# A change to a kernel

A Trainium2 kernel in Tile. Each change is traced through the code before it is run; then its result is given, and at the end why.

## The reference

~~~python
import numpy as np
import jax
import jax.numpy as jnp
def _softmax(x, axis=-1):
    return jax.nn.softmax(x, axis=axis)
def _gelu(x):
    return jax.nn.gelu(x, approximate=True)
def _silu(x):
    return jax.nn.silu(x)
def _sigmoid(x):
    return jax.nn.sigmoid(x)
def _layernorm(x, axis=-1, eps=1e-05):
    m = jnp.mean(x, axis=axis, keepdims=True)
    v = jnp.var(x, axis=axis, keepdims=True)
    return (x - m) / jnp.sqrt(v + eps)
def _scatter_add(tgt, idx, src, axis=0):
    return tgt.at[idx].add(src)
def _segment_sum(src, seg, n):
    return jax.ops.segment_sum(src, seg, n)
kernel_name = 'mk_prb_d1_jaxref_r2_e63069'
def setup_inputs(seed: int=0):
    np.random.seed(seed)
    _w = jnp.asarray
    def _L0_attn_setup():
        import jax, jax.numpy as jnp
        import numpy as np
        B, N, DM, H = (1, 1024, 512, 16)
        CURV = 1.0
        key = jax.random.key(seed)
        ks = jax.random.split(key, 5)
        s = 1.0 / np.sqrt(DM)
        x = jax.random.normal(ks[0], (B, N, DM), dtype=jnp.float32)
        Wq = jax.random.uniform(ks[1], (DM, DM), jnp.float32, -s, s)
        Wk = jax.random.uniform(ks[2], (DM, DM), jnp.float32, -s, s)
        Wv = jax.random.uniform(ks[3], (DM, DM), jnp.float32, -s, s)
        Wo = jax.random.uniform(ks[4], (DM, DM), jnp.float32, -s, s)
        return {'x': x, 'Wq': Wq, 'Wk': Wk, 'Wv': Wv, 'Wo': Wo}
    _L0_attn_in = _L0_attn_setup()
    def _L0_ffn_setup():
        import jax, jax.numpy as jnp
        import numpy as np
        INT4_QMAX = 7.0
        def simulate_quantize_int4(w):
            scale = jnp.max(jnp.abs(w)) / INT4_QMAX
            q = jnp.clip(jnp.round(w / scale), -8.0, 7.0)
            return q * scale
        key = jax.random.key(seed)
        k_x, k_w, k_bias, k_a, k_b = jax.random.split(key, 5)
        d_in, features, rank = (512, 512, 16)
        x = jax.random.normal(k_x, (4, 4096, d_in), dtype=jnp.float32)
        kernel = jax.random.normal(k_w, (d_in, features), dtype=jnp.float32)
        bias = jax.random.normal(k_bias, (features,), dtype=jnp.float32)
        a = jax.random.normal(k_a, (d_in, rank), dtype=jnp.float32) * (1.0 / np.sqrt(d_in))
        b = jax.random.normal(k_b, (rank, features), dtype=jnp.float32) * 0.01
        return {'x': x, 'kernel': kernel, 'bias': bias, 'a': a, 'b': b}
    _L0_ffn_in = _L0_ffn_setup()
    _d = {'L0_attn_x': _L0_attn_in['x'], 'L0_attn_Wq': _L0_attn_in['Wq'], 'L0_attn_Wk': _L0_attn_in['Wk'], 'L0_attn_Wv': _L0_attn_in['Wv'], 'L0_attn_Wo': _L0_attn_in['Wo'], 'L0_ffn_kernel': _L0_ffn_in['kernel'], 'L0_ffn_bias': _L0_ffn_in['bias'], 'L0_ffn_a': _L0_ffn_in['a'], 'L0_ffn_b': _L0_ffn_in['b']}
    _x0 = _d['L0_attn_x']
    _d['L0_attn_x'] = jax.random.normal(jax.random.fold_in(jax.random.key(seed), 1), (8, 1024, 512), dtype=_x0.dtype)
    del _x0
    return _d
def reference(L0_attn_x, L0_attn_Wq, L0_attn_Wk, L0_attn_Wv, L0_attn_Wo, L0_ffn_kernel, L0_ffn_bias, L0_ffn_a, L0_ffn_b):
    def _L0_attn_ref(x, Wq, Wk, Wv, Wo):
        import jax, jax.numpy as jnp
        import numpy as np
        B, N, DM, H = (1, 1024, 512, 16)
        CURV = 1.0
        b, n, d = x.shape
        hd = d // H
        def split_heads(t):
            return t.reshape(b, n, H, hd).transpose(0, 2, 1, 3)
        q = split_heads(x @ Wq.T)
        k = split_heads(x @ Wk.T)
        v = split_heads(x @ Wv.T)
        q_norm_sq = jnp.sum(q * q, axis=-1, keepdims=True)
        k_norm_sq = jnp.sum(k * k, axis=-1)[:, :, None, :]
        qk = jnp.einsum('bhnd,bhmd->bhnm', q, k)
        diff_sq = jnp.maximum(q_norm_sq + k_norm_sq - 2.0 * qk, 0.0)
        denom = jnp.maximum((1.0 - CURV * q_norm_sq) * (1.0 - CURV * k_norm_sq), 1e-06)
        cosh_arg = jnp.maximum(1.0 + 2.0 * CURV * diff_sq / denom, 1.0)
        distance = jnp.where(cosh_arg > 1.0, jnp.arccosh(jnp.maximum(cosh_arg, 1.0 + 1e-12)), 0.0)
        attn = jax.nn.softmax(-distance, axis=-1)
        out = jnp.einsum('bhnm,bhmd->bhnd', attn, v)
        out = out.transpose(0, 2, 1, 3).reshape(b, n, d)
        return out @ Wo.T
    def _L0_ffn_ref(x, kernel, bias, a, b):
        import jax, jax.numpy as jnp
        import numpy as np
        INT4_QMAX = 7.0
        def simulate_quantize_int4(w):
            scale = jnp.max(jnp.abs(w)) / INT4_QMAX
            q = jnp.clip(jnp.round(w / scale), -8.0, 7.0)
            return q * scale
        w = simulate_quantize_int4(kernel)
        y = jnp.einsum('bsd,df->bsf', x, w) + bias
        lora = jnp.einsum('bsr,rf->bsf', jnp.einsum('bsd,dr->bsr', x, a), b)
        return y + lora
    x = L0_attn_x
    xn = _layernorm(x, axis=-1)
    x = x + _L0_attn_ref(xn, L0_attn_Wq, L0_attn_Wk, L0_attn_Wv, L0_attn_Wo) + _L0_ffn_ref(xn, L0_ffn_kernel, L0_ffn_bias, L0_ffn_a, L0_ffn_b)
    return x
_drawn_inputs = setup_inputs
def setup_inputs(seed=0):
    import zlib
    import numpy as np
    out = dict(_drawn_inputs(seed))
    spreads = {}
    factors = {'L0_attn_Wq': 8.0,
     'L0_attn_Wk': 8.0,
     'L0_attn_Wv': 8.0,
     'L0_attn_Wo': 8.0,
     'L0_ffn_a': 8.0,
     'L0_ffn_b': 8.0}
    for name, (base, spread) in spreads.items():
        noise = np.random.default_rng([zlib.crc32(name.encode()), seed]).standard_normal(out[name].shape)
        drawn = base * np.exp(spread * noise) if base else spread * noise
        out[name] = jnp.asarray(drawn.astype(out[name].dtype))
    for name, factor in factors.items():
        out[name] = (out[name] * factor).astype(out[name].dtype)
    return out
~~~

## The kernel

This version passes the check below. Parts that the changes do not touch are left out, as marked.

~~~python
import math
from collections import deque
import concourse.bass as bass
import concourse.tile as tile
from concourse import mybir
from concourse._compat import with_exitstack
from concourse.masks import make_identity
F32 = mybir.dt.float32
I32 = mybir.dt.int32
F32R = mybir.dt.float32r
AF = mybir.ActivationFunctionType
ALU = mybir.AluOpType
AX = mybir.AxisListType
P = 128
HD = 32
N = 1024
HALF = 512
KT = 8
D = 512
DC = 4
LN_EPS = 1e-5
ROUND = 12582912.0
SQRT_SET = 3
LN_EXP_SET = 6
TINY = 1e-15
DENOM_MIN = 1e-6
V_SHIFT = 16
# ... lines 28 to 36 stand in the diff
def load_act_set(nc, which):
    nc.scalar.add_instruction(
        mybir.InstLoadActFuncSet(
            name=nc.get_next_instruction_name(),
            engine=mybir.EngineType.Activation,
            ins=[],
# ... lines 43 to 46 left out
class Fast:
    def __init__(self, ctx, tc, x, WqT, WkT, WvT, WoT, Wf, bias, laT, lb, out, least):
        self.tc, self.nc = tc, tc.nc
        self.x, self.out, self.least = x, out, least
        self.W = dict(q=WqT, k=WkT, v=WvT, o=WoT, f=Wf)
        self.bias, self.laT, self.lb = bias, laT, lb
        self.B = x.shape[0] // N
        self.const = ctx.enter_context(tc.tile_pool(name="const", bufs=1))
        self.pool = ctx.enter_context(tc.tile_pool(name="work", bufs=1))
        self.dram = ctx.enter_context(tc.tile_pool(name="dram", bufs=2, space=bass.MemoryType.DRAM))
        self.ps = ctx.enter_context(tc.tile_pool(name="ps", bufs=1, space=bass.MemoryType.PSUM))
        self.uid = 0
        self.events = {}
        self.now = -200
        self.prologue = True
        self.flip = 0
        self.stalls = 0
    def t(self, shape, tag, bufs=1, pool=None):
        self.uid += 1
        return (pool or self.pool).tile(shape, F32, tag=tag, name=f"{tag}_{self.uid}", bufs=bufs)
    def m(self, shape):
# ... lines 68 to 79 stand in the diff
        self.after(step - self.now, f, *args)
    def dma(self, steps, dst, src):
        self.after(steps, lambda: self.nc.sync.dma_start(dst, src))
    def setup(self):
        nc = self.nc
        self.ident = self.const.tile([P, P], F32, tag="ident", name="ident")
        make_identity(nc, self.ident)
        self.head_sum = self.const.tile([P, HD], F32, tag="head_sum", name="head_sum")
        nc.gpsimd.memset(self.head_sum, 0.0)
        for h in range(4):
            nc.gpsimd.memset(self.head_sum[h * HD : (h + 1) * HD, 8 * h : 8 * h + 1], 1.0)
        self.ones = self.const.tile([P, P], F32, tag="ones", name="ones")
        nc.gpsimd.memset(self.ones, 1.0)
# ... lines 93 to 106 left out
    def split_weight(self, which, scratch, layout):
# ... lines 108 to 110 left out
        src = self.W[which].rearrange("(c p) o -> p c o", p=P)
# ... lines 112 to 117 left out
        for i, part in enumerate((hi, w)):
            layout(scratch, i, part)
    def quantise(self, wf):
# ... lines 121 to 127 left out
        row = self.m([1, P])
# ... lines 129 to 148 left out
    def weights_qk(self):
        nc, dram = self.nc, self.dram
        self.wqk_d = dram.tile([DC, P, 2, 2, DC, P], F32, tag="wqk_d", name="wqk_d", bufs=1)
        for i, which in enumerate("qk"):
            def layout(d, j, part, i=i):
                for g in range(DC):
                    nc.sync.dma_start(d[g, :, i, j, :, :], part[:, :, g * P : (g + 1) * P])
            self.split_weight(which, self.wqk_d, layout)
    def weights_v(self):
        nc, dram = self.nc, self.dram
        self.wv_d = dram.tile([2, P, 2, DC, 2 * P], F32, tag="wv_d", name="wv_d", bufs=1)
        def layout(d, j, part):
            for h in range(2):
                nc.sync.dma_start(d[h, :, j, :, :], part[:, :, h * 2 * P : (h + 1) * 2 * P])
        self.split_weight("v", self.wv_d, layout)
    def weights_big(self):
        nc, dram = self.nc, self.dram
        self.big_d = {}
        for which in "fo":
            self.big_d[which] = dram.tile([P, 2, DC, D], F32, tag=f"w{which}_d", name=f"w{which}_d", bufs=1)
            def layout(d, j, part):
# ... lines 170 to 190 stand in the diff
    def passes(self, po, lhs, rhs, last=True):
        nc = self.nc
        n = 0
        for c in range(DC):
            for i, j in ((0, 0), (0, 1), (1, 0)):
                nc.tensor.matmul(po, r_(lhs(i, c)), r_(rhs(j, c)), start=(n == 0), stop=(last and n == 11))
# ... lines 197 to 203 stand in the diff
    @staticmethod
    def tokens(ap, b, t):
        r0 = b * N + t * P
# ... lines 207 to 220 stand in the diff
        self.nc.scalar.activation(rs, ve, AF.Sqrt)
# ... lines 222 to 228 stand in the diff
        nc.vector.tensor_scalar(nt, nt, -0.5, 1.5, ALU.mult, ALU.add)
# ... lines 230 to 236 stand in the diff
            self.after(3 + k, self.ln_stats, b, k)
# ... lines 238 to 246 stand in the diff
            self.xnT = self.t([P, 2, DC, N], "xnT")
        xnT = self.xnT
        xt = self.xin.pop((b, t))
        ptr = self.m([P, DC * P])
# ... lines 251 to 260 stand in the diff
        nc.scalar.copy(r_(hi), src)
        nc.vector.tensor_tensor(r_(lo), src, hi, ALU.subtract)
    def project_item(self, b, g, w, hf):
        nc = self.nc
        while self.chains < b * DC + g:
            yield None
# ... lines 267 to 284 stand in the diff
        pn = self.m([P, HALF])
        for hf in range(2):
            for w in range(2):
                q = w * 2 + hf
                nc.tensor.matmul(
                    pn[q * HD : (q + 1) * HD, :],
                    self.head_sum,
                    self.sq[w][:, hf * HALF : (hf + 1) * HALF],
                    start=True,
# ... lines 294 to 300 stand in the diff
    def norm_rows(self, st):
        nq = self.dram.tile([2, 4, 2, HALF], F32, tag="nq", name=f"nq_{self.now}", bufs=2)
        for w in range(2):
            src = st["n2"][w * 64 : (w + 1) * 64 : 8, :]
            self.nc.sync.dma_start(nq[w].rearrange("h f j -> f h j"), src)
        st["box"] = self.t([64, 7, P], "w", W)
        nt = st["nt"] = st["box"][:, 0, :]
        self.nc.sync.dma_start(nt, nq.rearrange("w h f (s j) -> (w h f s) j", j=P))
        self.after(3, self.norms, st)
    def norms(self, st):
        nc = self.nc
        nt = st["nt"]
        nc.vector.tensor_tensor(self.norm_min, self.norm_min, nt, ALU.min)
# ... lines 314 to 328 left out
    def spread(self, st):
        nc = self.nc
        nb = self.dram.tile([2, 2, 4, N], F32, tag="nb", name=f"nb_{self.now}", bufs=2)
# ... lines 332 to 344 left out
    def scale(self, st, w):
        raw = st["raw"][w]
# ... lines 347 to 354 left out
    def scale_lo(self, st, w):
        raw, hi = st["raw"][w], st["bc"][w]
        self.nc.vector.tensor_tensor(r_(raw), raw, hi, ALU.subtract)
        self.dma(1, st["od"][w, 2 * w], raw)
        if w == 1:
            self.chains += 1
            b, g = st["bg"]
            pr = (b * DC + g) * 2
            self.after(2, self.waiting.extend, [(st, 0, pr), (st, 1, pr + 1)])
    def operands(self, st, i, pair):
        nc = self.nc
        ops = []
        for w, tag in ((0, "opq"), (1, "opk")):
            op = self.t([KR, 2, N], tag, 2)
            for hh in range(2):
                h = 2 * i + hh
                nc.sync.dma_start(op[0:96, hh, :], st["od"][w, :, h * HD : (h + 1) * HD, :])
            nc.sync.dma_start(op[96:KR, :, :], st["nd"][2 * w : 2 * w + 6, w, 2 * i : 2 * i + 2, :])
            ops.append(op)
        self.ops[pair] = ops
# ... lines 375 to 391 stand in the diff
        if t == KT - 2:
            self.after(1, self.value_sum, b, h, 1)
    def value_sum(self, b, h, t):
        v = self.v[b, h]
        if t == 1:
            self.vs[b, h] = self.t([P, 2, P], "vs", 1)
        vs = self.vs[b, h]
        for k in range(2):
            before = v[k][:, 0, :] if t == 1 else vs[:, k, :]
            self.nc.gpsimd.tensor_tensor(vs[:, k, :], before, v[k][:, t, :], ALU.add)
# ... lines 402 to 408 stand in the diff
            yield None
        vs = self.vs.pop((b, h)).rearrange("p k d -> p (k d)")
        pv = self.m([P, 4])
        for i in range(4):
            for hf in range(2):
                nc.tensor.matmul(
                    pv[hf * 64 : (hf + 1) * 64, i : i + 1],
                    vs[:, i * 64 : (i + 1) * 64],
                    self.ones[:, 0:1],
                    start=True,
# ... lines 419 to 426 stand in the diff
        nc = self.nc
        if t == 0:
# ... lines 429 to 437 stand in the diff
        yield T_MM
        n = 0
        for c in range(DC):
            for i, j in ((0, 0), (0, 1), (1, 0)):
                nc.tensor.matmul(po, r_(xnT[:, i, c, toks]), r_(big[:, j, c, :]), start=False, stop=(n == 11))
                n += 1
# ... lines 444 to 457 stand in the diff
        nc.sync.dma_start(aT, src[:, :, :, t * P : (t + 1) * P])
        self.out_in[b, t] = aT
    def out_item(self, b, t):
        nc = self.nc
        if (b, t) not in self.out_in:
            self.out_load(b, t)
        if t + 1 < KT and t != 5:
            self.out_load(b, t + 1)
        aT, pk = self.out_in.pop((b, t)), self.pk[b, t // 2 * 2]
        row = pk[:, t % 2, :]
        big = self.big
        po = self.m([P, D])
        for _ in self.passes(po, lambda i, c: aT[:, i, c, :], lambda i, c: big[:, i, c, :]):
# ... lines 471 to 477 stand in the diff
    def scores(self, i):
# ... lines 479 to 485 stand in the diff
                psc[:, cols], r_(opk[:, hh, kt * P : (kt + 1) * P]), r_(opq[:, hh, cols]), start=True, stop=True
            )
# ... lines 488 to 566 stand in the diff
        nc = self.nc
        rd = self.dram.tile([4, HALF], F32, tag="rd", name=f"rd_{pair}", bufs=2)
        nc.sync.dma_start(rd.rearrange("q (p j) -> (q p) j", j=16), rec)
        rb = self.t([P, HALF], "ds", 2)
        nc.sync.dma_start(rb, rd.unsqueeze(1).to_broadcast([4, HD, HALF]))
        self.after(3, self.normalise, pair, rb)
    def evacuate(self, pair):
        b, g, pr = pair // 8, (pair % 8) // 2, pair % 2
# ... lines 575 to 581 stand in the diff
        self.nc.vector.tensor_tensor(o, o, rb, ALU.mult)
        self.after(1, self.normalise_hi, pair, o)
    def normalise_hi(self, pair, o):
        hi = self.t([P, HALF], "oh", 1)
        self.nc.scalar.copy(r_(hi), o)
        self.after(1, self.normalise_lo, pair, o, hi)
    def normalise_lo(self, pair, o, hi):
        b, g, pr = pair // 8, (pair % 8) // 2, pair % 2
        if pair % 8 == 0:
            self.attn[b] = self.dram.tile([2, D, N], F32, tag="attn", name=f"attn_{b}", bufs=2)
        self.nc.vector.tensor_tensor(r_(o), o, hi, ALU.subtract)
# ... lines 593 to 606 stand in the diff
        self.setup()
        self.ones2 = self.ones[0:2, :]
        self.weights_qk()
        self.weights_v()
        T = B * S
        items = deque()
        def add(b0, due, cost, f, *args):
# ... lines 614 to 671 stand in the diff
            drain(items.popleft()[3](0, k))
        for k in range(5):
            it = items.popleft()
            drain(it[3](*it[4]))
        for k in range(4):
            it = items.popleft()
            drain(it[3](*it[4]))
        while len(self.waiting) < 2:
            self.now += 1
            run_events()
        self.now += 1
        run_events()
        self.operands(*self.waiting.pop(0))
        assert 0 in self.ops, (self.now, self.events.keys())
        self.weights_big()
        self.load_big("f")
        self.now = -1
        before, self.events = self.events, {}
# ... lines 690 to 770 stand in the diff
        nc.sync.dma_start(row, mn)
        nc.vector.tensor_reduce(self.least, row, AX.X, ALU.min)
@with_exitstack
def fast_block(ctx, tc, *args):
    Fast(ctx, tc, *args).run()
@with_exitstack
def general_block(ctx, tc, x, WqT, WkT, WvT, WoT, Wf, bias, la, lb, out):
    nc = tc.nc
    B = x.shape[0] // N
    HG = P // HD
    R = la.shape[1]
    TH = HALF // P
    load_act_set(nc, LN_EXP_SET)
    const = ctx.enter_context(tc.tile_pool(name="g_const", bufs=1))
    pool = ctx.enter_context(tc.tile_pool(name="g_work", bufs=2))
    dram = ctx.enter_context(tc.tile_pool(name="g_dram", bufs=2, space=bass.MemoryType.DRAM))
    ps_s = ctx.enter_context(tc.tile_pool(name="g_ps_s", bufs=2, space=bass.MemoryType.PSUM))
    ps_av = ctx.enter_context(tc.tile_pool(name="g_ps_av", bufs=2, space=bass.MemoryType.PSUM))
    ps_m = ctx.enter_context(tc.tile_pool(name="g_ps_m", bufs=2, space=bass.MemoryType.PSUM))
# ... lines 790 to 810 left out
    def weight(src, name):
        w = const.tile([P, DC, src.shape[1]], F32, tag=name, name=name)
        nc.scalar.dma_start(w, src.rearrange("(c p) o -> p c o", p=P))
        return w
    wq = weight(WqT, "wq")
    wk = weight(WkT, "wk")
    wv = weight(WvT, "wv")
# ... lines 818 to 823 left out
    def quantise():
# ... lines 825 to 830 left out
        row = ps_m.tile([1, P], F32, tag="m", name="q_row")
# ... lines 832 to 844 left out
    xnT = {}
    def layer_norm(b, t):
        hf, j = divmod(t, TH)
        if j == 0:
            xnT[hf] = pool.tile([P, DC, HALF], F32, tag="xnT", name=f"xnT_{hf}", bufs=4)
        dst = xnT[hf]
        xt = pool.tile([P, D], F32, tag="x_in", name=f"x_{t}", bufs=3)
        nc.sync.dma_start(xt, rows(x, b, t))
        stats = pool.tile([P, nc.vector.BN_STATS_DIM], F32, tag="stats", name=f"st_{t}")
        mv = pool.tile([P, nc.vector.BN_AGGR_DIM], F32, tag="mv", name=f"mv_{t}")
        nc.vector.bn_stats(stats, xt)
        nc.vector.bn_aggr(mv, stats)
        rs = pool.tile([P, 1], F32, tag="rs", name=f"rs_{t}")
        ve = pool.tile([P, 1], F32, tag="ve", name=f"ve_{t}")
        nc.vector.tensor_scalar(ve, mv[:, 1:2], LN_EPS, None, ALU.add)
        nc.scalar.activation(rs, mv[:, 1:2], AF.Ln, bias=b_eps)
        nc.scalar.activation(rs, rs, AF.Exp, bias=b_zero, scale=-0.5)
        nt = pool.tile([P, 1], F32, tag="nt", name=f"nt_{t}")
# ... lines 863 to 874 left out
    def project(b, g, which, hf):
        s = groups.setdefault(g, Group())
        if which == "q" and hf == 0:
            s.pairs = {
                w: [
                    pool.tile([P, N], F32, tag=f"pair_{w}", name=f"{w}_{g}_{i}", bufs=3)
                    for i in range(HG // 2)
                ]
                for w in "qk"
            }
            s.sq = {}
        w = wq if which == "q" else wk
        pp = ps_m.tile([P, HALF], F32, tag="m", name=f"pp_{g}_{which}_{hf}")
        for c in range(DC):
            nc.tensor.matmul(
                pp, w[:, c, g * P : (g + 1) * P], xnT[hf][:, c, :], start=(c == 0), stop=(c == DC - 1)
            )
        sq = pool.tile([P, HALF], F32, tag="sq", name=f"sq_{g}_{which}_{hf}", bufs=3)
        nc.scalar.activation(sq, pp, AF.Square, bias=b_zero)
        s.sq[which, hf] = sq
        cols = slice(hf * HALF, (hf + 1) * HALF)
        for h in range(HG):
            r0 = (h % 2) * 64
            dst = s.pairs[which][h // 2][r0 : r0 + HD, cols]
            src = pp[h * HD : (h + 1) * HD, :]
            if which == "q":
                nc.vector.tensor_scalar(dst, src, -2.0, None, ALU.mult)
            else:
                nc.vector.tensor_copy(dst, src)
# ... lines 904 to 926 left out
        for i, rec in enumerate((qa, s.kb)):
# ... lines 928 to 933 left out
        pr = ps_m.tile([64, P], F32, tag="m", name=f"pr_{g}")
# ... lines 935 to 962 left out
        src = s.nd[h].rearrange("s n -> (s n)").partition_broadcast(P)
        nc.sync.dma_start(s.a[h].rearrange("p s n -> p (s n)"), src)
    attn = {}
    def scores(b, g, h, kt):
        s = groups[g]
        r0 = (h % 2) * 64
        rows = slice(r0, r0 + HD + 2)
        qp, kp = s.pairs["q"][h // 2], s.pairs["k"][h // 2]
        psc = ps_s.tile([P, N], F32, tag="psc", name=f"psc_{g}_{h}_{kt}")
        for hf in range(2):
            cols = slice(hf * HALF, (hf + 1) * HALF)
            nc.tensor.matmul(
                psc[:, cols], kp[rows, kt * P : (kt + 1) * P], qp[rows, cols], start=True, stop=True
            )
        a = s.a[h]
        bp, bm = (s.kb[:, h, i, kt : kt + 1] for i in range(2))
        u = pool.tile([P, N], F32, tag="u", name=f"u_{g}_{h}_{kt}", bufs=3)
        nc.vector.tensor_scalar(u, a[:, 1, :], bm, 1.0 / DENOM_MIN, ALU.mult, ALU.min)
        nc.vector.scalar_tensor_tensor(u, a[:, 0, :], bp, u, ALU.mult, ALU.min)
        nc.vector.scalar_tensor_tensor(u, psc, 0.0, u, ALU.max, ALU.mult)
        w = pool.tile([P, N], F32, tag="w", name=f"w_{g}_{h}_{kt}", bufs=5)
        nc.vector.scalar_tensor_tensor(w, u, 1.0, u, ALU.add, ALU.mult)
        nc.scalar.activation(w, w, AF.Ln, bias=b_lift, scale=2.0**-V_SHIFT)
        nc.scalar.activation(w, w, AF.Exp, bias=b_shift, scale=0.5)
        nc.gpsimd.tensor_tensor(w, w, u, ALU.add)
        return w
    def weights(w):
        nc.scalar.activation(w, w, AF.Ln, bias=b_one, scale=2.0)
        nc.scalar.activation(w, w, AF.Exp, bias=b_zero, scale=-1.0)
    pav_of = {}
    def average(b, g, h, kt, w):
        s = groups[g]
        if kt == 0:
            pav_of[g, h] = ps_av.tile([P, HALF], F32, tag="pav", name=f"pav_{g}_{h}")
        pav = pav_of[g, h]
        for hf in range(2):
            nc.tensor.matmul(
                pav[hf * 64 : hf * 64 + HD + 1, :],
                s.v[:, kt, h, :],
                w[:, hf * HALF : (hf + 1) * HALF],
                start=(kt == 0),
                stop=(kt == KT - 1),
            )
        if kt == KT - 1:
            normalise(b, g, h, pav_of.pop((g, h)))
# ... lines 1008 to 1011 left out
        for hf in range(2):
            nc.vector.tensor_copy(avT[:, hf * HALF : (hf + 1) * HALF], pav[hf * 64 : hf * 64 + HD + 1, :])
        av = ps_m.tile([P, KT, HD + 1], F32, tag="m", name=f"av_{g}_{h}")
        for t in range(KT):
            nc.tensor.transpose(av[:, t, :], avT[:, t * P : (t + 1) * P], ident[: HD + 1, : HD + 1])
        rec = pool.tile([P, KT, 1], F32, tag="rec", name=f"rec_{g}_{h}")
        nc.vector.reciprocal(rec, av[:, :, HD : HD + 1])
        c0 = g * P + h * HD
# ... lines 1020 to 1024 left out
        hf, j = divmod(t, TH)
        toks = slice(j * P, (j + 1) * P)
        xr = pool.tile([P, D], F32, tag="x_res", name=f"xr_{t}", bufs=3)
# ... lines 1028 to 1040 left out
        po = ps_m.tile([P, D], F32, tag="m", name=f"po_{t}")
# ... lines 1042 to 1079 left out
def kernel(**inputs):
# ... lines 1081 to 1084 left out
    B, N_, D_ = x.shape
# ... lines 1086 to 1100 left out
    args = [
        nc.dram_tensor(f"in_{n}", a.shape, mybir.dt.from_np(a.dtype), kind="ExternalInput").ap()
# ... lines 1103 to 1110 left out
~~~

## The check

Each version is built for the chip and then run in the instruction-level simulator with its race detector on. The run must end, and the outputs must be finite and agree with the reference within bounds. A version can fail by a data race, a semaphore race, a deadlock, NaN or inf, wrong values, a read of memory that it has not written, or a refusal by the build. The simulator fills memory that was never written with NaN and refuses most reads of bytes that still belong to an earlier tile. Tile gives a tile its slot at its first write; tiles of one tag take their slots in the order in which the code first writes them, while other ready work may be reordered; a deadlock over slots is found when the kernel is built.

## Change 1, to the kernel above

~~~diff
--- before.py
+++ after.py
@@ -28,9 +28,14 @@
 V_LIFT = 1e-19
 KR = 102
 NORM_LEAST = 16.0
-CAP = 2.4
-LAG = 8
-W = 11
+CAP = 2.0
+LAG = 5
+ON_POOL = (0, 2, 3, 5, 6)
+W = 13
+M_BUFS = 2
+CHAIN = 22
+V_AFTER = (0, 2)
+DONE = "products issued"
 T_MM = 0.216
 def r_(ap):
     return ap.bitcast(F32R)
@@ -68,12 +73,12 @@
         self.uid += 1
         tag = "m"
         if self.prologue:
-            self.flip = (self.flip + 1) % 4
+            self.flip = (self.flip + 1) % 2
             if self.flip:
-                return self.ps.tile([P, 2 * HALF], F32, tag="psc", name=f"mp_{self.uid}", bufs=3)[
+                return self.ps.tile([P, 2 * HALF], F32, tag="psc", name=f"mp_{self.uid}", bufs=2)[
                     : shape[0], : shape[1]
                 ]
-        return self.ps.tile(shape, F32, tag=tag, name=f"m_{self.uid}", bufs=1)
+        return self.ps.tile(shape, F32, tag=tag, name=f"m_{self.uid}", bufs=M_BUFS)
     def after(self, steps, f, *args):
         self.events.setdefault(max(self.now + steps, self.now + 1), []).append((f, args))
     def at(self, step, f, *args):
@@ -170,21 +175,26 @@
                 nc.sync.dma_start(d[:, j, :, :], part)
             self.split_weight(which, self.big_d[which], layout)
         self.bias2 = self.const.tile([2, D], F32, tag="bias2", name="bias2")
-        b0 = self.t([1, D], "row", 3)
-        b1 = self.t([1, D], "row", 3)
+        b0 = self.t([1, D], "row", 4)
+        b1 = self.t([1, D], "row", 4)
         nc.scalar.dma_start(b0, self.bias)
         nc.vector.tensor_copy(r_(b1), b0)
         nc.vector.tensor_tensor(r_(b0), b0, b1, ALU.subtract)
         nc.sync.dma_start(self.bias2[0:1, :], b1)
         nc.sync.dma_start(self.bias2[1:2, :], b0)
-    def load_w(self, kind, n):
-        w = self.t([P, 2 * 2 * DC * P], "wst")
+    def next_w(self):
+        if not self.w_parts:
+            return
+        kind, n, part = self.w_parts.popleft()
+        w = self.t([P, 2 * DC * P], "wst", 3)
         if kind == "qk":
-            self.wqk = w.rearrange("p (w i c o) -> p w i c o", w=2, i=2, c=DC)
-            self.nc.sync.dma_start(self.wqk, self.wqk_d[n])
+            src = self.wqk_d[n, :, part]
+            w = w.rearrange("p (i c o) -> p i c o", i=2, c=DC)
         else:
-            self.wv = w.rearrange("p (i c o) -> p i c o", i=2, c=DC)
-            self.nc.sync.dma_start(self.wv, self.wv_d[n])
+            src = self.wv_d[n, :, part]
+            w = w.rearrange("p (c o) -> p c o", c=DC)
+        self.nc.sync.dma_start(w, src)
+        self.w_loaded.append(w)
     def load_big(self, which):
         self.big = self.t([P, 2, DC, D], "big")
         self.nc.sync.dma_start(self.big, self.big_d[which])
@@ -197,7 +207,7 @@
                 n += 1
                 yield
     def ln_load(self, b, k):
-        xt = self.t([P, 2, D], "row", 3)
+        xt = self.t([P, 2, D], "row", 4)
         self.nc.sync.dma_start(xt, self.tokens(self.x, b, 2 * k))
         for j in range(2):
             self.xin[b, 2 * k + j] = xt[:, j, :]
@@ -207,14 +217,14 @@
         return ap[r0 : r0 + 2 * P, :].rearrange("(t p) d -> p t d", p=P)
     def ln_stats(self, b, k):
         nc = self.nc
-        mv = self.t([P, 2, 2], "mv", 2)
+        mv = self.t([P, 2, 2], "mv", 4)
         xts = [self.xin[b, t] for t in (2 * k, 2 * k + 1)]
         for j, xt in enumerate(xts):
-            stats = self.t([P, nc.vector.BN_STATS_DIM], "stats", 2)
+            stats = self.t([P, nc.vector.BN_STATS_DIM], "stats", 4)
             nc.vector.bn_stats(stats, xt)
             nc.vector.bn_aggr(mv[:, j, :], stats)
-        rs = self.t([P, 2], "rs", 2)
-        ve = self.t([P, 2], "ve", 2)
+        rs = self.t([P, 2], "rs", 4)
+        ve = self.t([P, 2], "ve", 4)
         nc.vector.tensor_scalar(ve, mv[:, :, 1], LN_EPS, None, ALU.add)
         self.after(1, self.ln_root, b, k, mv, rs, ve, xts)
     def ln_root(self, b, k, mv, rs, ve, xts):
@@ -222,7 +232,7 @@
         self.after(1, self.ln_apply, b, k, mv, rs, ve, xts)
     def ln_apply(self, b, k, mv, rs, ve, xts):
         nc = self.nc
-        nt = self.t([P, 2], "nt_", 2)
+        nt = self.t([P, 2], "nt_", 4)
         nc.vector.reciprocal(rs, rs)
         nc.vector.tensor_tensor(nt, rs, rs, ALU.mult)
         nc.vector.tensor_tensor(nt, nt, ve, ALU.mult)
@@ -230,7 +240,7 @@
         nc.vector.tensor_tensor(rs, rs, nt, ALU.mult)
         for j, xt in enumerate(xts):
             nc.vector.tensor_scalar(xt, xt, mv[:, j, 0:1], rs[:, j : j + 1], ALU.subtract, ALU.mult)
-        self.normed |= {(b, 2 * k), (b, 2 * k + 1)}
+        self.after(1, self.normed.update, [(b, 2 * k), (b, 2 * k + 1)])
     def ln_start(self, b):
         for k in range(2):
             self.ln_load(b, k)
@@ -238,9 +248,6 @@
         yield 0.0
     def ln_item(self, b, t):
         nc = self.nc
-        if t == 0 and b:
-            self.ln_load(b, 2)
-            self.after(2, self.ln_stats, b, 2)
         while (b, t) not in self.normed:
             yield None
         if t == 0:
@@ -251,10 +258,11 @@
         for c in range(DC):
             nc.tensor.transpose(ptr[:, c * P : (c + 1) * P], xt[:, c * P : (c + 1) * P], self.ident)
             yield 0.11
-        yield None
-        if t == 1:
-            self.ln_load(b, 3)
-            self.after(2, self.ln_stats, b, 3)
+        yield DONE
+        later = {1: 2, 3: 3}.get(t) if b else {1: 3}.get(t)
+        if later:
+            self.ln_load(b, later)
+            self.after(3, self.ln_stats, b, later)
         src = ptr.rearrange("p (c j) -> p c j", c=DC)
         hi = xnT[:, 0, :, t * P : (t + 1) * P]
         lo = xnT[:, 1, :, t * P : (t + 1) * P]
@@ -267,18 +275,17 @@
         if w == 0 and hf == 0:
             self.raw = [self.t([P, N], f"raw{i}") for i in range(2)]
             self.sq = [self.t([P, N], "w", W) for _ in range(2)]
-        raw, wqk, xnT = self.raw, self.wqk, self.xnT
+        if hf == 0:
+            self.wqk = self.w_loaded.popleft()
+        raw, sq, wqk, xnT = self.raw, self.sq, self.wqk, self.xnT
         pp = self.m([P, HALF])
         cols = slice(hf * HALF, (hf + 1) * HALF)
-        for _ in self.passes(pp, lambda i, c: wqk[:, w, i, c, :], lambda i, c: xnT[:, i, c, cols]):
+        for _ in self.passes(pp, lambda i, c: wqk[:, i, c, :], lambda i, c: xnT[:, i, c, cols]):
             yield T_MM
-        if w == 1 and hf == 1:
-            if g in (0, 2):
-                self.load_w("v", g // 2)
-            elif g == 1 or b + 1 < self.B:
-                self.load_w("qk", (g + 1) % DC)
-        yield None
-        nc.scalar.activation(self.sq[w][:, cols], pp, AF.Square)
+        if hf == 1:
+            self.next_w()
+        yield DONE
+        nc.scalar.activation(sq[w][:, cols], pp, AF.Square)
         nc.vector.tensor_scalar(raw[w][:, cols], pp, 1.0 if w else -2.0, None, ALU.mult)
     def square_sums_item(self, b, g):
         nc = self.nc
@@ -294,7 +301,7 @@
                     stop=True,
                 )
                 yield 0.235
-        yield None
+        yield DONE
         n2 = self.t([P, HALF], "w", W)
         nc.scalar.copy(n2, pn)
         self.after(1, self.norm_rows, dict(raw=self.raw, n2=n2, bg=(b, g)))
@@ -375,17 +382,19 @@
     def value_item(self, b, h, t):
         nc = self.nc
         if t == 0:
-            self.v[b, h] = [self.t([P, KT, P], "v", 3) for _ in range(2)]
+            self.wv = [self.w_loaded.popleft() for _ in range(2)]
+            self.v[b, h] = [self.t([P, KT, P], "v", 4) for _ in range(2)]
         v, xnT, wv = self.v[b, h], self.xnT, self.wv
         pv = self.m([P, 2 * 2 * P])
         for j in range(2):
             toks = slice((t + j) * P, (t + j + 1) * P)
             po = pv[:, j * 2 * P : (j + 1) * 2 * P]
-            for _ in self.passes(po, lambda i, c: xnT[:, i, c, toks], lambda i, c: wv[:, i, c, :]):
+            for _ in self.passes(po, lambda i, c: xnT[:, i, c, toks], lambda i, c: wv[i][:, c, :]):
                 yield T_MM / 2
         if t == KT - 2:
-            self.load_w("qk", 1 + 2 * h)
-        yield None
+            self.next_w()
+            self.next_w()
+        yield DONE
         src = pv.rearrange("p (j k d) -> p j k d", j=2, k=2)
         for k in range(2):
             nc.scalar.copy(v[k][:, t : t + 2, :], src[:, :, k, :])
@@ -402,7 +411,7 @@
         if t + 1 < KT:
             self.after(1, self.value_sum, b, h, t + 1)
         else:
-            self.summed.add((b, h))
+            self.after(3, self.summed.add, (b, h))
     def value_sum_item(self, b, h):
         nc = self.nc
         while (b, h) not in self.summed:
@@ -419,8 +428,8 @@
                     stop=True,
                 )
                 yield 0.16
-        yield None
-        sv = self.t([P, 4], "sv", 2)
+        yield DONE
+        sv = self.t([P, 4], "sv", 4)
         nc.vector.tensor_copy(sv, pv)
         self.sv[b, h] = sv
     def ffn_item(self, b, t):
@@ -429,9 +438,10 @@
             self.park[b] = self.dram.tile([KT // 2, P, 2, D], F32, tag="park", name=f"park_{b}", bufs=2)
         xnT, big = self.xnT, self.big
         if t % 2 == 0:
-            self.xr = self.t([P, 2, D], "row", 3)
+            self.xr = self.t([P, 2, D], "row", 4)
             nc.sync.dma_start(self.xr, self.tokens(self.x, b, t))
-        xr = self.xr[:, t % 2, :]
+        xr = self.xr
+        row = xr[:, t % 2, :]
         po = self.m([P, D])
         toks = slice(t * P, (t + 1) * P)
         nc.tensor.matmul(po, r_(self.ones2), r_(self.bias2), start=True, stop=False)
@@ -444,14 +454,14 @@
                 yield T_MM
         if t == KT - 1 and b:
             self.load_big("o")
-        yield None
-        nc.vector.tensor_tensor(xr, po, xr, ALU.add)
+        yield DONE
+        nc.vector.tensor_tensor(row, po, row, ALU.add)
         if t % 2:
-            self.dma(1, self.park[b][t // 2], self.xr)
+            self.dma(1, self.park[b][t // 2], xr)
     def out_load(self, b, t):
         nc = self.nc
         if t % 2 == 0:
-            self.pk[b, t] = self.t([P, 2, D], "row", 3)
+            self.pk[b, t] = self.t([P, 2, D], "row", 4)
             nc.sync.dma_start(self.pk[b, t], self.park[b][t // 2])
         aT = self.t([P, 2, DC, P], "aT", 2)
         src = self.attn[b].rearrange("i (c p) n -> p i c n", p=P)
@@ -471,7 +481,7 @@
             yield T_MM
         if t == KT - 1 and b + 2 < self.B:
             self.load_big("f")
-        yield None
+        yield DONE
         nc.vector.tensor_tensor(row, po, row, ALU.add)
         if t % 2:
             self.dma(1, self.tokens(self.out, b, t - 1), self.pk.pop((b, t - 1)))
@@ -479,7 +489,7 @@
         nc = self.nc
         pair, kt, hh = i // 16, (i % 16) // 2, i % 2
         opq, opk = self.ops[pair]
-        psc = self.ps.tile([P, N], F32, tag="psc", name=f"psc_{i}", bufs=3)
+        psc = self.ps.tile([P, N], F32, tag="psc", name=f"psc_{i}", bufs=2)
         for hf in range(2):
             cols = slice(hf * HALF, (hf + 1) * HALF)
             nc.tensor.matmul(
@@ -488,79 +498,54 @@
         self.psc[i] = psc
     @staticmethod
     def on_pool(i):
-        return i % 8 in (1, 3, 5)
+        return i % 8 in ON_POOL
     def act1(self, i):
         self.w[i] = self.t([P, N], "w", W)
         self.nc.scalar.activation(self.w[i], self.psc[i], AF.Relu)
     def mid(self, i):
-        w = self.w[i]
-        psc = self.psc[i]
-        self.s[i] = w
-        if self.on_pool(i):
-            self.s[i] = self.t([P, N], "w", W)
-            self.psc.pop(i)
-        self.nc.vector.scalar_tensor_tensor(self.s[i], psc, 2.0, w, ALU.add, ALU.mult)
+        s = self.s[i] = self.t([P, N], "w", W)
+        self.nc.vector.scalar_tensor_tensor(s, self.psc.pop(i), 2.0, self.w[i], ALU.add, ALU.mult)
     def act2(self, i):
         self.nc.scalar.activation(self.s[i], self.s[i], AF.Sqrt)
     def weight(self, i):
         w, s = self.w[i], self.s.pop(i)
-        if self.on_pool(i):
-            self.nc.gpsimd.tensor_tensor(w, w, s, ALU.subtract)
-        else:
-            self.nc.vector.scalar_tensor_tensor(w, self.psc.pop(i), 0.0, s, ALU.max, ALU.subtract)
-    def presum(self, i):
-        pair, kt, hh = i // 16, (i % 16) // 2, i % 2
-        ws = self.t([P, N], "ws", 5)
-        self.nc.gpsimd.tensor_tensor(ws, self.w[i - 2], self.w[i], ALU.add)
-        self.ws[pair, kt // 2, hh] = ws
+        engine = self.nc.gpsimd if self.on_pool(i) else self.nc.vector
+        engine.tensor_tensor(w, w, s, ALU.subtract)
     def average(self, pair, kt):
-        nc = self.nc
         b, g, pr = pair // 8, (pair % 8) // 2, pair % 2
+        v = self.v[b, g // 2][g % 2]
+        c0 = pr * 64
+        self.sums("pav", pair, kt, [v[:, kt, c0 + hh * HD : c0 + (hh + 1) * HD] for hh in range(2)])
+    def totals(self, pair, kt):
+        self.sums("den", pair, kt, [self.ones[:, 0:HD]] * 2)
+        for hh in range(2):
+            del self.w[pair * 16 + kt * 2 + hh]
+    def sums(self, tag, pair, kt, lhs):
+        nc = self.nc
         if kt == 0:
-            self.pav[pair] = self.ps.tile([P, HALF], F32, tag="pav", name=f"pav_{pair}", bufs=1)
-        pav = self.pav[pair]
-        v = self.v[b, g // 2][g % 2]
+            self.acc[tag, pair] = self.ps.tile([P, HALF], F32, tag=tag, name=f"{tag}_{pair}", bufs=1)
+        acc = self.acc[tag, pair]
         for hf in range(2):
             for hh in range(2):
                 q = hf * 2 + hh
-                c0 = pr * 64 + hh * HD
+                w = self.w[pair * 16 + kt * 2 + hh]
                 nc.tensor.matmul(
-                    pav[q * HD : (q + 1) * HD, :],
-                    v[:, kt, c0 : c0 + HD],
-                    self.w[pair * 16 + kt * 2 + hh][:, hf * HALF : (hf + 1) * HALF],
+                    acc[q * HD : (q + 1) * HD, :],
+                    lhs[hh],
+                    w[:, hf * HALF : (hf + 1) * HALF],
                     start=(kt == 0),
                     stop=(kt == KT - 1),
                 )
-    def den_item(self, pair, part):
-        nc = self.nc
-        pd = self.m([P, HALF])
-        for k in range(2):
-            for hf in range(2):
-                for hh in range(2):
-                    q = hf * 2 + hh
-                    ws = self.ws[pair, part * 2 + k, hh]
-                    nc.tensor.matmul(
-                        pd[q * HD : (q + 1) * HD, :],
-                        self.ones[:, 0:HD],
-                        ws[:, hf * HALF : (hf + 1) * HALF],
-                        start=(k == 0),
-                        stop=(k == 1),
-                    )
-                    yield 0.235
-        yield None
+    def evacuate_totals(self, pair):
         ds = self.t([P, HALF], "ds", 2)
-        nc.scalar.copy(ds, pd)
-        if part == 0:
-            self.dc[pair] = self.t([P, 2, 16], "dc", 2)
-        dc = self.dc[pair]
-        self.dma(1, dc[:, part, :], ds[0:P:HD, :])
-        if part == 1:
-            self.after(3, self.inverse, pair)
-    def inverse(self, pair):
-        nc = self.nc
-        dc = self.dc.pop(pair)
-        rec = self.t([P, 16], "rec", 2)
-        nc.vector.scalar_tensor_tensor(rec, dc[:, 0, :], float(N), dc[:, 1, :], ALU.add, ALU.add)
+        self.nc.scalar.copy(ds, self.acc.pop(("den", pair)))
+        dc = self.t([P, 16], "dc", 4)
+        self.dma(1, dc, ds[0:P:HD, :])
+        self.after(3, self.inverse, pair, dc)
+    def inverse(self, pair, dc):
+        nc = self.nc
+        rec = self.t([P, 16], "rec", 4)
+        nc.vector.tensor_scalar(rec, dc, float(N), None, ALU.add)
         nc.vector.reciprocal(rec, rec)
         self.after(1, self.inverse_rows, pair, rec)
     def inverse_rows(self, pair, rec):
@@ -575,7 +560,7 @@
         o = self.t([P, HALF], "o", 1)
         sv = self.sv[b, g // 2]
         i = (g % 2) * 2 + pr
-        self.nc.scalar.activation(o, self.pav.pop(pair), AF.Identity, bias=sv[:, i : i + 1])
+        self.nc.scalar.activation(o, self.acc.pop(("pav", pair)), AF.Identity, bias=sv[:, i : i + 1])
         self.o[pair] = o
     def normalise(self, pair, rb):
         o = self.o.pop(pair)
@@ -593,14 +578,17 @@
         r0 = g * P + pr * 64
         for j, part in enumerate((hi, o)):
             self.dma(1, self.attn[b][j, r0 : r0 + 64, :].rearrange("p (f j) -> f p j", f=2), part)
+    def alone(self, f, args):
+        return f == self.square_sums_item or f == self.project_item and args[1:] == (0, 0, 0)
     def run(self):
         nc = self.nc
         self.ops, self.v, self.vs, self.sv, self.park, self.attn, self.out_in = {}, {}, {}, {}, {}, {}, {}
         self.s = {}
-        self.psc, self.w, self.ws, self.pav, self.dc, self.o = {}, {}, {}, {}, {}, {}
+        self.psc, self.w, self.acc, self.o = {}, {}, {}, {}
         B = self.B
         S = 128
         self.xin, self.normed, self.chains = {}, set(), 0
+        self.w_parts, self.w_loaded = deque(), deque()
         self.waiting, self.pk, self.summed = [], {}, set()
         for k in range(3):
             self.ln_load(0, k)
@@ -614,58 +602,68 @@
             items.append((b0, due, cost, f, args))
         for b in range(B):
             s = b * S
-            for t in range(KT):
-                add(-10000, s - 28, 0.44, self.ln_item, b, t)
-            def project(g):
-                nb, due = -10000, s + g * 32 - 18
-                for hf in range(2):
-                    for w in range(2):
-                        add(nb, due, 12 * T_MM, self.project_item, b, g, w, hf)
-                add(nb, due, 0.94, self.square_sums_item, b, g)
+            def project(b, g):
+                due = b * S + g * 32 - CHAIN
+                for w in range(2):
+                    for hf in range(2):
+                        add(-10000, due, 12 * T_MM, self.project_item, b, g, w, hf)
+                add(-10000, due, 0.94, self.square_sums_item, b, g)
+            def norm(b, t0, t1):
+                for t in range(t0, t1):
+                    add(-10000, b * S - CHAIN, 0.44, self.ln_item, b, t)
             def value(h):
                 for t in range(0, KT, 2):
-                    add(-10000, s + 64 * h - 3, 12 * T_MM, self.value_item, b, h, t)
+                    add(-10000, s + 64 * h + LAG - 2, 12 * T_MM, self.value_item, b, h, t)
             def value_sum(h):
-                add(-10000, s + 64 * h + 4, 1.28, self.value_sum_item, b, h)
-            def project_out(t0, t1):
-                for t in range(t0, t1):
-                    add(s + 16, s + S - 42, 12 * T_MM, self.out_item, b - 1, t)
+                add(-10000, s + 64 * h + 10, 1.28, self.value_sum_item, b, h)
+            def project_out(b, t0, t1):
+                if b >= 0:
+                    for t in range(t0, t1):
+                        add((b + 1) * S + 16, (b + 2) * S, 12 * T_MM, self.out_item, b, t)
             def ffn(t0, t1):
                 for t in range(t0, t1):
                     add(-10000, s + S - 60, 13 * T_MM, self.ffn_item, b, t)
             last = b + 1 == B
-            project(0)
-            if b > 1:
-                for t in (6, 7):
-                    add(-10000, s - 4, 12 * T_MM, self.out_item, b - 2, t)
+            if b == 0:
+                norm(0, 0, KT)
+                project(0, 0)
+            project_out(b - 2, 5, 6)
             value(0)
-            project(1)
+            project_out(b - 2, 6, 8)
+            project(b, 1)
             value_sum(0)
-            ffn(0, 4)
-            project(2)
-            ffn(4, 5)
+            ffn(0, 3)
+            project(b, 2)
+            ffn(3, 5)
             value(1)
             ffn(5, 8)
             value_sum(1)
-            if b == 0:
-                add(-10000, s + S - 42, 0.0, self.ln_start, b + 1)
-            if b:
-                project_out(0, 2)
-            project(3)
-            if b:
-                project_out(2, 8 if last else 5)
-            if b and not last:
-                add(-10000, s + S - 42, 0.0, self.ln_start, b + 1)
-                project_out(5, 6)
+            if not last:
+                add(-10000, s + S - 50, 0.0, self.ln_start, b + 1)
+            project(b, 3)
+            if last:
+                project_out(b - 1, 0, KT)
+            else:
+                for n in range(4):
+                    project_out(b - 1, n, n + 1)
+                    norm(b + 1, 2 * n, 2 * n + 2)
+                project_out(b - 1, 4, 5)
+                project(b + 1, 0)
         for k in range(3):
             self.ln_stats(0, k)
-        self.load_w("qk", 0)
+        for b in range(B):
+            for g in range(DC):
+                self.w_parts.extend(("qk", g, w) for w in range(2))
+                if g in V_AFTER:
+                    self.w_parts.extend(("v", V_AFTER.index(g), i) for i in range(2))
+        for _ in range(3):
+            self.next_w()
         def run_events():
             for f, args in self.events.pop(self.now, ()):
                 f(*args)
         def drain(gen):
             for c in gen:
-                if c is None:
+                if c in (None, DONE):
                     self.now += 1
                     run_events()
         for k in range(8):
@@ -690,81 +688,73 @@
         for k in sorted(before):
             self.events.setdefault(max(k, 0), []).extend(before[k])
         self.prologue = False
-        self.scores(0)
-        cur = None
-        credit = 0.0
-        urgent = None
-        paused = False
-        i = 0
-        self.now = -1
-        while i < T + LAG or items or self.events or cur is not None:
-            self.now += 1
-            go = i + 1 >= T or (i + 1) // 16 in self.ops
-            if go and i < T:
-                self.act1(i)
-                if i + 1 < T:
-                    self.scores(i + 1)
-                self.mid(i)
-            if paused:
-                c = next(cur, "end")
-                paused = c is None
-                if c == "end":
-                    cur = None
-                elif c is not None:
-                    credit -= c
-            if go and 0 <= i - 1 < T:
-                self.act2(i - 1)
-                self.weight(i - 1)
-            j = {5: 2, 7: 3, 0: 6, 1: 7}.get(i % 8)
-            if go and j is not None:
-                j = i - {2: 3, 3: 4, 6: 2, 7: 2}[j]
-                if 0 <= j < T:
-                    self.presum(j)
-                    if j % 8 == 7:
-                        items.appendleft((i, i + 200, 0.0, self.den_item, (j // 16, j % 16 // 8)))
-                        urgent = i + 4
-            av = go and i % 2 == 0 and 0 <= i - LAG < T
-            if av:
-                j = (i - LAG) // 2
-                pair, kt = j // KT, j % KT
-                self.average(pair, kt)
-                if kt == KT - 1:
-                    self.after(1, self.evacuate, pair)
-            if self.waiting and self.waiting[0][2] * 16 - 15 <= i:
-                self.operands(*self.waiting.pop(0))
-            run_events()
-            if not go:
-                self.stalls += 1
-            rate, cum = 0.0, 0.0
-            for b0, due, cost, f, args in items:
-                cum += cost
-                if due <= i + 160:
-                    rate = max(rate, cum / max(due - i, 1))
-                else:
-                    break
-            credit = min(credit + rate + 0.235, 6.0) if i < T else 1e9
-            spent = 0.47 if av else 0.0
-            while not paused and (credit > 0 and (spent < CAP or i >= T) or urgent is not None and i >= urgent):
-                if cur is None:
-                    if not items or items[0][0] > i - 0:
+        engines = {getattr(mybir.EngineType, e) for e in ("PE", "Activation", "DVE", "Pool")}
+        with self.tc.manual_schedule(engines=engines):
+            self.scores(0)
+            cur = None
+            credit = 0.0
+            pending = []
+            i = 0
+            self.now = -1
+            while i < T + LAG or items or self.events or cur is not None or pending:
+                self.now += 1
+                go = i + 1 >= T or (i + 1) // 16 in self.ops
+                if go and i < T:
+                    self.act1(i)
+                    if i + 1 < T:
+                        self.scores(i + 1)
+                    self.mid(i)
+                for it in pending:
+                    assert next(it, None) is None
+                pending = []
+                if go and 0 <= i - 1 < T:
+                    self.act2(i - 1)
+                    self.weight(i - 1)
+                av = go and 0 <= i - LAG < T
+                if av:
+                    j = (i - LAG) // 2
+                    pair, kt = j // KT, j % KT
+                    odd = (i - LAG) % 2
+                    (self.totals if odd else self.average)(pair, kt)
+                    if kt == KT - 1:
+                        self.after(1, self.evacuate_totals if odd else self.evacuate, pair)
+                if self.waiting and self.waiting[0][2] * 16 - 15 <= i:
+                    self.operands(*self.waiting.pop(0))
+                run_events()
+                if not go:
+                    self.stalls += 1
+                rate, cum = 0.0, 0.0
+                for b0, due, cost, f, args in items:
+                    cum += cost
+                    if due <= i + 160:
+                        rate = max(rate, cum / max(due - i, 1))
+                    else:
                         break
-                    it = items.popleft()
-                    cur = it[3](*it[4])
-                    if it[3] == self.den_item:
-                        urgent = None
-                c = next(cur, "end")
-                if c == "end":
-                    cur = None
-                elif c is None:
-                    paused = True
-                    break
-                else:
-                    credit -= c
-                    spent += c
-            i += go
-            if go and i == T:
-                for t in range(KT):
-                    items.append((i + 16, i + 20, 12 * T_MM, self.out_item, (B - 1, t)))
+                credit = min(credit + rate, 6.0) if i < T else 1e9
+                spent = 0.94 if av else 0.0
+                while credit > 0 and (spent < CAP or i >= T):
+                    if cur is None:
+                        if not items or items[0][0] > i or len(pending) == M_BUFS:
+                            break
+                        if pending and self.alone(*items[0][3:]):
+                            break
+                        it = items.popleft()
+                        cur = it[3](*it[4])
+                    c = next(cur, "end")
+                    if c is None:
+                        break
+                    if c == "end":
+                        cur = None
+                    elif c == DONE:
+                        pending.append(cur)
+                        cur = None
+                    else:
+                        credit -= c
+                        spent += c
+                i += go
+                if go and i == T:
+                    for t in range(KT):
+                        items.append((i + 16, i + 20, 12 * T_MM, self.out_item, (B - 1, t)))
         mn = self.t([64, 1], "mn")
         nc.vector.tensor_reduce(mn, self.norm_min, AX.X, ALU.min)
         row = self.t([1, 64], "mnr")
~~~

### Trace

1. Hunks in order.
 - Constants: `CAP`, `LAG = 5`, `ON_POOL`, `W = 13`, `M_BUFS = 2`, `CHAIN`, `V_AFTER`, `DONE`.
 - `m`: `psc` 3→2 slots, `m` 1→2, flip modulo 2.
 - `load_w` becomes `next_w`: tag `wst`, 3 slots of 4 KiB, queues `w_parts` and `w_loaded`.
 - `row` 3→4; small LN tags 2→4; `normed` one step later; `ln_load` moved.
 - Project, square-sum, value, ffn and out items: `yield DONE`, locals captured, weights popped.
 - `v` 3→4, `sv` 4, `summed` later.
 - `mid` always takes a second `w` tile; `weight` is a plain subtract.
 - `presum` and `den_item` go; `totals`/`sums` accumulate in a `den` bank; `dc` becomes `[P, 16]`.
 - `run`: new item order, `pending`, `manual_schedule` over PE, Activation, DVE and Pool.

2. PSUM. Before: psc 3×2 + m 1 + pav 1 = 8 banks. After: psc 2×2 + m 2 + pav 1 + den 1 = 8. The Trainium skill's PSUM page gives 8 banks of 2 KiB, so it fits exactly.

3. SBUF changes: w +8192 bytes, ws −20480, wst 8192→12288 (+4096), row +4096, v +4096; net 0. `dc` goes 256→256. Small LN, `sv` and `rec` growth is some hundred bytes. Large tags: xnT 32768, big 16384, raw 8192, w 53248, operands 32768, v 16384, vs 1024, row 16384, wst 12288, ds 4096, o and oh 4096, aT 8192 = 205824. Printed constants ident 512, ones 512, head_sum 128, bias2 2048 give 209024, against about 212992. About 3.9 KB remains for small tags. Lines left out prevent a full total, but the old printed total was the same apart from those few hundred bytes.

4. Does `den` lose sums through start flags? Each `q` covers 32 partitions, and each quadrant gets `start` at kt 0 only. The same page says clearing is per bank × quadrant, so four groups coexist. `lhs` is `ones[:, 0:HD]`, giving 32 output rows. The result is the sum of w over 1024 keys; `inverse` adds `float(N)`, matching the old two-part sum.

5. Is the single den bank free for the next pair? `totals` kt 7 at step s, `evacuate_totals` at s+1, next `totals` kt 0 at s+2. The copy is emitted before the next start. The same spacing holds for pav. `acc.pop(("den", pair))` matches the key written.

6. `mid`/`weight` algebra: w = relu(p), s = (p+2)·w, sqrt, w − s. The old DVE form `max(p,0) − s` equals this. Pool reads w and s only, both SBUF, so no Pool operand lies in PSUM.

7. Can `w` slots deadlock under fixed engine order? At `mid(i)` with i = 2k+6, live tiles are w(2k)..w(2k+6), s(i−1), s(i): 9. Two `sq` tiles make 11; n2, box and the spread tiles come after `sq` is released, though their count sits partly in unprinted lines. Even if s(i) had to take w(2k)'s slot, its last reader is `totals` on PE in the same step. PE first runs `scores(i+1)`, which needs only psc(i−1), freed by `mid(i−1)`. DVE waits for PE, and PE does not wait for that DVE instruction. No cycle.

8. `m` slots: a new item opens only when `len(pending) < 2`, and pending is flushed at the next step before items resume. At most cur plus one pending, or two pending, are held. Two suffice.

9. Reads before an evacuation is written? Square sums read `sq` written after DONE; `alone` blocks them until pending is empty. Project (g=0, w=0, hf=0) reads xnT written by LN evacuations; `alone` covers it, and later readers follow. Does a new `self.raw` replace the one a pending square-sum records? `while self.chains < b * DC + g` holds the next project until `scale_lo`, after `norm_rows`. Closed.

10. Weight order. Parts: q0,k0,v0a,v0b,q1,k1,q2,k2,v1a,v1b,q3,k3. Start loads q0,k0,v0a. Project 0 loads v0b and q1. Value 0 pops v0a,v0b and loads k1,q2. Project 1 loads k2,v1a; project 2 loads v1b,q3; value 1 loads k3 and the next q0; project 3 loads the next k0,v0a. The batch ends in the starting state, never above 3 live. `wv_d[n, :, part]` is [P, 4, 256] = 1024 elements, matching `w`; `wqk_d[n, :, part]` is [P, 2, 4, 128], also 1024. The q/k index agrees with `w` because the loop is now w outside hf.

11. `row` slots, 4, in a middle batch: A0,A1 (ln_start), P0, A2, P2, A3, P4, P6, R0,R2,R4,R6. P2 replaces A0, whose transposes were emitted in LN item 1. A3 replaces A1 after LN item 3. P4 replaces P0, stored after out item 1. P6 replaces A2 or P2, both finished. R4 replaces P4 after out 5, R6 replaces P6 after out 7. A2 and P2 may swap order without harm. In batch 0, three loads, then k=3, then b0 and b1 replace rows already normalised and transposed. Closed.

12. Prologue: the queue starts with 8 LN items, 4 projects, square sums, 4 value items; `project_out(-2)` adds none. Drain counts 8, 5, 4 match, and `drain` accepts DONE.

13. Timing of `attn`. Pair 7 of a batch: average at s+3, totals s+4, copy s+5, DMA s+6, inverse s+8, rows s+9, normalise s+12, hi s+13, lo s+14, DMA s+15. Out items open at s+16. One step of margin, and ordered. `attn[b]` is first written around s+31, after out(b−2) due at s.

14. `sv` is needed at `evacuate`, s+20. `value_sum` is due s+10, behind project(b,1). In batch 0 that is about 12.6 units at more than 1.06 per step, done near step 12. Later batches depend on the chain of project 0, due s−22; the chain's exact length is partly in unprinted lines, but about 40 steps are available.

15. `big`: f is used through ffn 7, then o loads if b is not 0; out 7 reloads f while b+2<B. For b=7 the order is out 5, f, ffn, o, out 6, out 7. `v`: 4 slots; value 0 of the next batch reuses tiles last read at s+67 and runs near s+100 or later.

16. No fault was found. The riskiest new access is `s` in `mid` drawing from 13 `w` slots under fixed engine order, closed by PE's `scores(i+1)` needing only psc(i−1). What remains is scheduler lateness and spare SBUF in unprinted lines. The forecast is a pass.

Verdict before the run: it passes the check (chance of passing: 79 in 100).

### Result

The version passed the check.

## Why change 1 passed

A near version gave wrong values:

~~~text
output 0 (8, 1024, 512): relative error 8.668e-01 (under 2e-2 is asked for); farthest at (5, 233, 64): 1.5074224472045898 for -113.82072448730469
~~~

From that version to this one:

~~~diff
--- before.py
+++ after.py
@@ -278,5 +278,5 @@
         if hf == 0:
             self.wqk = self.w_loaded.popleft()
-        raw, wqk, xnT = self.raw, self.wqk, self.xnT
+        raw, sq, wqk, xnT = self.raw, self.sq, self.wqk, self.xnT
         pp = self.m([P, HALF])
         cols = slice(hf * HALF, (hf + 1) * HALF)
@@ -286,5 +286,5 @@
             self.next_w()
         yield DONE
-        nc.scalar.activation(self.sq[w][:, cols], pp, AF.Square)
+        nc.scalar.activation(sq[w][:, cols], pp, AF.Square)
         nc.vector.tensor_scalar(raw[w][:, cols], pp, 1.0 if w else -2.0, None, ALU.mult)
     def square_sums_item(self, b, g):
@@ -441,5 +441,6 @@
             self.xr = self.t([P, 2, D], "row", 4)
             nc.sync.dma_start(self.xr, self.tokens(self.x, b, t))
-        xr = self.xr[:, t % 2, :]
+        xr = self.xr
+        row = xr[:, t % 2, :]
         po = self.m([P, D])
         toks = slice(t * P, (t + 1) * P)
@@ -455,7 +456,7 @@
             self.load_big("o")
         yield DONE
-        nc.vector.tensor_tensor(xr, po, xr, ALU.add)
+        nc.vector.tensor_tensor(row, po, row, ALU.add)
         if t % 2:
-            self.dma(1, self.park[b][t // 2], self.xr)
+            self.dma(1, self.park[b][t // 2], xr)
     def out_load(self, b, t):
         nc = self.nc
~~~

One item whose products are issued may wait in `pending` (which holds at most `M_BUFS`, and at that count nothing more is popped) while the loop pops the next item in the same step, so anything read from `self` after `yield DONE` can already belong to a later item.

`ffn_item` was the exposed place. In the near version the odd item read `self.xr` after its DONE, in `self.dma(1, self.park[b][t // 2], self.xr)`. If the following even item had started, `self.xr` was already its new `row` tile. `park` then got raw x rows of later tokens, and the sum with the ffn term was never stored.

The message fits: token 233 lies in tile t = 1, whose store fills `park[b][0]`, and `ffn(0, 3)` puts t = 2 directly behind it. A value of 1.507 for -113.8 looks like a missing ffn term (likely; the message names no line). Here `xr = self.xr` is taken before the yield, and both `row` and the store use it.

The `sq` local seems not needed for correctness (not run separately): `alone` empties `pending` before `square_sums_item`, which precedes the next assignment of `self.sq`.

The kernel before the change had the same late `self.xr`, protected because a `paused` item resumed before another could start. The rule comes from the code.

On a chip. No chip run of this version is shown, and a pass in the simulator leaves that open.

The trace in hindsight. The forecast was right. No single step decided it: step 9 came nearest, testing late reads of `self.raw`, `sq` and xnT across DONE, but not `self.xr`. Step 1 lists "locals captured" and no later step asks why; step 11 follows the `row` slots, not the name that selects the tile to store. Step 16 therefore named the `w` slots as riskiest.

Recounted and holding: 8 banks; 205824 and 209024 bytes; 9 live `w` tiles; 12 weight parts with 3 live; the attn store at s+15 against s+16. Steps 3, 7 and 14 leaned partly on left-out lines; the pass settles for this build that space and slots suffice, and that `sv` is ready in time.

To carry over. When a change lets another generator item start between an item's yield and its tail, list every `self` attribute read after the yield and check that it was captured before it, or that the next item that reassigns it is held back.
